# Software-pipelining the expert loop: the second down projection and the spare rows' down projection move one expert group later on all engines

A Trainium2 kernel in raw Bass, reviewed for correctness before it was run.

## The reference

~~~python
import numpy as np
import jax
import jax.numpy as jnp
def _softmax(x, axis=-1):
    return jax.nn.softmax(x, axis=axis)
def _gelu(x):
    return jax.nn.gelu(x, approximate=True)
def _silu(x):
    return jax.nn.silu(x)
def _sigmoid(x):
    return jax.nn.sigmoid(x)
def _layernorm(x, axis=-1, eps=1e-05):
    m = jnp.mean(x, axis=axis, keepdims=True)
    v = jnp.var(x, axis=axis, keepdims=True)
    return (x - m) / jnp.sqrt(v + eps)
def _scatter_add(tgt, idx, src, axis=0):
    return tgt.at[idx].add(src)
def _segment_sum(src, seg, n):
    return jax.ops.segment_sum(src, seg, n)
kernel_name = 'mk_prb_d1_jaxref_r8_febe3a'
def setup_inputs(seed: int=0):
    np.random.seed(seed)
    _w = jnp.asarray
    def _L0_attn_setup():
        import jax, jax.numpy as jnp
        import numpy as np
        D_MODEL = 256
        NUM_HEADS = 16
        D_K = D_MODEL // NUM_HEADS
        SEQ = 256
        BATCH = 2
        THETA = 10000.0
        def _rope_tables(seq_len, d_k, theta, dtype):
            pos = jnp.arange(seq_len, dtype=dtype)[:, None]
            inv = theta ** (-(jnp.arange(0, d_k, 2, dtype=dtype) / d_k))
            ang = pos * inv
            sin = jnp.repeat(jnp.sin(ang), 2, axis=1)
            cos = jnp.repeat(jnp.cos(ang), 2, axis=1)
            return (sin, cos)
        def _apply_rope(x, sin, cos):
            xp = x.reshape(x.shape[:-1] + (x.shape[-1] // 2, 2))
            swapped = jnp.stack((-xp[..., 1], xp[..., 0]), axis=-1).reshape(x.shape)
            return x * cos + swapped * sin
        key = jax.random.key(seed)
        ks = jax.random.split(key, 5)
        s = 1.0 / np.sqrt(D_MODEL)
        return {'x': jax.random.normal(ks[0], (BATCH, SEQ, D_MODEL), jnp.float32), 'wq': jax.random.normal(ks[1], (D_MODEL, D_MODEL), jnp.float32) * s, 'wk': jax.random.normal(ks[2], (D_MODEL, D_MODEL), jnp.float32) * s, 'wv': jax.random.normal(ks[3], (D_MODEL, D_MODEL), jnp.float32) * s, 'wo': jax.random.normal(ks[4], (D_MODEL, D_MODEL), jnp.float32) * s}
    _L0_attn_in = _L0_attn_setup()
    def _L0_ffn_setup():
        import jax, jax.numpy as jnp
        import numpy as np
        B, S, H = (2, 256, 256)
        E, K, I = (64, 8, 96)
        def _moe_forward(hidden_states, gate_weight, w_gate, w_up, w_down):
            b, s, h = hidden_states.shape
            x = hidden_states.reshape(-1, h)
            logits = x.astype(jnp.float32) @ gate_weight.astype(jnp.float32).T
            scores = jax.nn.softmax(logits, axis=-1)
            topk_w, topk_idx = jax.lax.top_k(scores, K)
            topk_w = topk_w / jnp.sum(topk_w, axis=-1, keepdims=True)
            flat_ids = topk_idx.reshape(-1)
            expanded = jnp.repeat(x, K, axis=0)
            order = jnp.argsort(flat_ids)
            sorted_tokens = expanded[order]
            group_sizes = jnp.zeros((E,), jnp.int32).at[flat_ids].add(1)
            g = jax.lax.ragged_dot(sorted_tokens, w_gate, group_sizes)
            u = jax.lax.ragged_dot(sorted_tokens, w_up, group_sizes)
            out = jax.lax.ragged_dot(jax.nn.silu(g) * u, w_down, group_sizes)
            inv = jnp.argsort(order)
            outs = out[inv].reshape(-1, K, h)
            y = jnp.sum(outs * topk_w[:, :, None], axis=1)
            return y.reshape(b, s, h)
        key = jax.random.key(seed)
        k0, k1, k2, k3, k4 = jax.random.split(key, 5)
        hidden_states = jax.random.normal(k0, (B, S, H), dtype=jnp.float32)
        gate_weight = jax.random.normal(k1, (E, H), dtype=jnp.float32) * 0.02
        w_gate = jax.random.normal(k2, (E, H, I), dtype=jnp.float32) * 0.02
        w_up = jax.random.normal(k3, (E, H, I), dtype=jnp.float32) * 0.02
        w_down = jax.random.normal(k4, (E, I, H), dtype=jnp.float32) * 0.02
        return {'hidden_states': hidden_states, 'gate_weight': gate_weight, 'w_gate': w_gate, 'w_up': w_up, 'w_down': w_down}
    _L0_ffn_in = _L0_ffn_setup()
    _d = {'L0_attn_x': _L0_attn_in['x'], 'L0_attn_wq': _L0_attn_in['wq'], 'L0_attn_wk': _L0_attn_in['wk'], 'L0_attn_wv': _L0_attn_in['wv'], 'L0_attn_wo': _L0_attn_in['wo'], 'L0_ffn_gate_weight': _L0_ffn_in['gate_weight'], 'L0_ffn_w_gate': _L0_ffn_in['w_gate'], 'L0_ffn_w_up': _L0_ffn_in['w_up'], 'L0_ffn_w_down': _L0_ffn_in['w_down']}
    _x0 = _d['L0_attn_x']
    _d['L0_attn_x'] = jax.random.normal(jax.random.fold_in(jax.random.key(seed), 1), (1, 1024, 256), dtype=_x0.dtype)
    del _x0
    return _d
def reference(L0_attn_x, L0_attn_wq, L0_attn_wk, L0_attn_wv, L0_attn_wo, L0_ffn_gate_weight, L0_ffn_w_gate, L0_ffn_w_up, L0_ffn_w_down):
    def _L0_attn_ref(x, wq, wk, wv, wo):
        import jax, jax.numpy as jnp
        import numpy as np
        D_MODEL = 256
        NUM_HEADS = 16
        D_K = D_MODEL // NUM_HEADS
        SEQ = 256
        BATCH = 2
        THETA = 10000.0
        def _rope_tables(seq_len, d_k, theta, dtype):
            pos = jnp.arange(seq_len, dtype=dtype)[:, None]
            inv = theta ** (-(jnp.arange(0, d_k, 2, dtype=dtype) / d_k))
            ang = pos * inv
            sin = jnp.repeat(jnp.sin(ang), 2, axis=1)
            cos = jnp.repeat(jnp.cos(ang), 2, axis=1)
            return (sin, cos)
        def _apply_rope(x, sin, cos):
            xp = x.reshape(x.shape[:-1] + (x.shape[-1] // 2, 2))
            swapped = jnp.stack((-xp[..., 1], xp[..., 0]), axis=-1).reshape(x.shape)
            return x * cos + swapped * sin
        B, S, D = x.shape
        H, dk = (NUM_HEADS, D_K)
        q = jnp.einsum('bsd,hkd->bhsk', x, wq.reshape(H, dk, D))
        k = jnp.einsum('bsd,hkd->bhsk', x, wk.reshape(H, dk, D))
        v = jnp.einsum('bsd,hkd->bhsk', x, wv.reshape(H, dk, D))
        sin, cos = _rope_tables(S, dk, THETA, x.dtype)
        q = _apply_rope(q, sin, cos)
        k = _apply_rope(k, sin, cos)
        scores = jnp.einsum('bhqk,bhsk->bhqs', q, k) / jnp.sqrt(jnp.asarray(dk, x.dtype))
        causal = jnp.triu(jnp.ones((S, S), dtype=bool), k=1)
        scores = jnp.where(causal, -jnp.inf, scores)
        attn = jax.nn.softmax(scores, axis=-1)
        out = jnp.einsum('bhqs,bhsv->bqhv', attn, v).reshape(B, S, H * dk)
        return jnp.einsum('bsf,df->bsd', out, wo)
    def _L0_ffn_ref(hidden_states, gate_weight, w_gate, w_up, w_down):
        import jax, jax.numpy as jnp
        import numpy as np
        B, S, H = (2, 256, 256)
        E, K, I = (64, 8, 96)
        def _moe_forward(hidden_states, gate_weight, w_gate, w_up, w_down):
            b, s, h = hidden_states.shape
            x = hidden_states.reshape(-1, h)
            logits = x.astype(jnp.float32) @ gate_weight.astype(jnp.float32).T
            scores = jax.nn.softmax(logits, axis=-1)
            topk_w, topk_idx = jax.lax.top_k(scores, K)
            topk_w = topk_w / jnp.sum(topk_w, axis=-1, keepdims=True)
            flat_ids = topk_idx.reshape(-1)
            expanded = jnp.repeat(x, K, axis=0)
            order = jnp.argsort(flat_ids)
            sorted_tokens = expanded[order]
            group_sizes = jnp.zeros((E,), jnp.int32).at[flat_ids].add(1)
            g = jax.lax.ragged_dot(sorted_tokens, w_gate, group_sizes)
            u = jax.lax.ragged_dot(sorted_tokens, w_up, group_sizes)
            out = jax.lax.ragged_dot(jax.nn.silu(g) * u, w_down, group_sizes)
            inv = jnp.argsort(order)
            outs = out[inv].reshape(-1, K, h)
            y = jnp.sum(outs * topk_w[:, :, None], axis=1)
            return y.reshape(b, s, h)
        return _moe_forward(hidden_states, gate_weight, w_gate, w_up, w_down)
    x = L0_attn_x
    xn = _layernorm(x, axis=-1)
    x = x + _L0_attn_ref(xn, L0_attn_wq, L0_attn_wk, L0_attn_wv, L0_attn_wo) + _L0_ffn_ref(xn, L0_ffn_gate_weight, L0_ffn_w_gate, L0_ffn_w_up, L0_ffn_w_down)
    return x
_drawn_inputs = setup_inputs
def setup_inputs(seed=0):
    import zlib
    import numpy as np
    out = dict(_drawn_inputs(seed))
    spreads = {}
    factors = {'L0_ffn_gate_weight': 8.0, 'L0_ffn_w_gate': 8.0, 'L0_ffn_w_up': 8.0, 'L0_ffn_w_down': 8.0}
    for name, (base, spread) in spreads.items():
        noise = np.random.default_rng([zlib.crc32(name.encode()), seed]).standard_normal(out[name].shape)
        drawn = base * np.exp(spread * noise) if base else spread * noise
        out[name] = jnp.asarray(drawn.astype(out[name].dtype))
    for name, factor in factors.items():
        out[name] = (out[name] * factor).astype(out[name].dtype)
    return out
~~~

## The kernel before

This version passed the check below.

Parts that the change does not touch are left out, as marked.

~~~python
from contextlib import ExitStack
import concourse.bass as bass
from concourse import mybir
F32 = mybir.dt.float32
F32R = mybir.dt.float32r
BF16 = mybir.dt.bfloat16
I32 = mybir.dt.int32
U32 = mybir.dt.uint32
ALU = mybir.AluOpType
ACT = mybir.ActivationFunctionType
AX = mybir.AxisListType
P = 128
N = 1024
D = 256
NT = N // P
DC = D // P
H = 16
DK = D // H
HG = 4
G = H // HG
VW = 32
VC = 20
E = 64
K = 8
I = 96
W_ROW = DC * 2 * I
EXTRA = 32
EXTRA_BITS = 5
CAP = P + EXTRA
EG = 4
NG = E // EG
XR = 272
ID, WEIGHT = D, D + 1
XROWS = N * K + 2 * P
SPILL_UNITS = 2 * P
TURN = 21
SPILL_TURNS = 3
BIG = float(1 << 20)
GBUFS = 4
MASKED = -1.0e30
TAKEN = -3.0e38
EPS = 1e-5
LN_BATCHES = (0, 2, 5, NT)
BOUNDED = "the table is made of experts clamped to E - 1"
B_BANKS, PV_BANK, A_BANKS = (0, 1, 2), 3, (5, 6, 7)
RING, GU_BANKS, EXTRA_BANK = (0, 1, 2), (5, 3), 7
HALF = N // 2
CT = NT // 2
AHEAD = HG * 12
FIRST_STEPS = 6
OUT_START = 12
NEG_LAG = 2
STAGE_DMAS = 5
SLOTS = 3
BEFORE_EXPERTS = 3
def a_units(i):
    if i < CT:
        low, width = [], (i + 1) * P
    else:
        low, width = [((j,), 0, HALF, False) for j in range(HG)], (i + 1 - CT) * P
    heads = min(HG, HALF // width)
    return low + [(tuple(range(j, j + heads)), HALF if i >= CT else 0, width, True) for j in range(0, HG, heads)]
def halves(kt):
    return [(max(kt * P, lo), lo + HALF) for lo in (0, HALF) if kt * P < lo + HALF]
def attention_order():
    stream = []
    for g in range(G):
# ... lines 68 to 70 left out
        for n, i in enumerate(tiles):
            units = a_units(i)
            for u, (heads, _, width, _) in enumerate(units):
                stream.append((len(heads) * width // P, [("max", g, i, u)]))
                if u == min(NEG_LAG, len(units) - 1) and n == CT:
                    stream.append((0, [("neg", g, tiles[0] // CT)]))
                if u == NEG_LAG and n == 0 and g > 1:
# ... lines 78 to 82 left out
    for g in range(-1, G + 1):
        weight = [step + 1 + (step or (NT if g > 0 else 0)) for step in range(NT)]
        for step in range(NT):
            for j in range(HG):
# ... lines 87 to 91 left out
                if g == G - 1 and step * HG + j >= OUT_START:
                    n = step * HG + j - OUT_START
                    here += [("att", n)] if n < NT else []
                    here += [("out", n - 1)] if 1 <= n <= NT else []
                if g < 0:
                    first = HG * CT * (CT + 1) // 2
                    share = first * (j + 1) // HG if step == 0 else \
                        first + (group_work + AHEAD - first) * min(step, FIRST_STEPS) // FIRST_STEPS
                else:
                    share = group_work * (g + 1) + AHEAD + group_work * (
                        sum(weight[:step]) * HG + weight[step] * (j + 1)) // (sum(weight) * HG)
                while stream and (taken < share or stream[0][0] == 0):
                    work, units = stream.pop(0)
                    taken += work
                    here += units
    return at
def ring_order():
    order = [("x", 0, 0), ("x", 0, 1)]
    for n in range(NG):
        for p in range(2):
            order += [("x", n + 1, p)] if n + 1 < NG else []
            order += [("y", n, p)]
    return order
def build(nc, x, cos, sin, w_in, w_out, w_gu, w_down, out):
    ctx = ExitStack()
    with ctx:
        def sb(name, shape, dt=F32):
            return ctx.enter_context(nc.sbuf_tensor(name, shape, dt))
        def sem(name):
            return ctx.enter_context(nc.semaphore(name))
        def dram(name, shape, dt=F32):
            return nc.dram_tensor(name, shape, dt).ap()
        WIN = 3 * D + E
        LUMP = 2 * P
        qk_parts = dram("qk_parts", [2 * D, 2, N])
        xd = dram("expert_rows", [XROWS, XR])
        yd = dram("rank_results", [N * K, D])
        x_sb = sb("x_sb", [P, NT, D])
        rows_sb = [sb(f"rows{a}", [P, NT * XR]) for a in range(2)]
        rows, rows_twin = (r[:, :].rearrange("p (t d) -> p t d", d=XR) for r in rows_sb)
# ... lines 132 to 173 left out
        lane_f = sb("lane_f", [P, 1])
        drop = sb("drop", [P, NG, EG + 1])
        drop_spill = sb("drop_spill", [P, SPILL_UNITS // EG])
        drop_now = sb("drop_now", [P, 1])
# ... lines 178 to 197 left out
        def front_sb(name, shape, dt=F32):
            return front.enter_context(nc.sbuf_tensor(name, shape, dt))
# ... lines 200 to 212 left out
        wdn = [rows_sb[0][:, 0:EG * D], probs_flat[:, at[0]:at[0] + at[1]]]
        xe = [rows_sb[1][:, 0:(EG + 1) * XR], probs_flat[:, at[0] + at[1]:sum(at)]]
        xe = [b.rearrange("p (e d) -> p e d", d=XR) for b in xe]
        same = att_flat[:, 0:NT * E].rearrange("p (t e) -> p t e", e=E)
        slot0 = [sb("qz0", [P, 2, HG, HALF], F32R), sb("kz0", [P, 2, HG, HALF], F32R)]
        second = ExitStack()
        slot1 = [second.enter_context(nc.sbuf_tensor(name, [P, 2, HG, HALF], F32R)) for name in ("qz1", "kz1")]
        second.close()
        work = sb("work", [P, 2 * 2 * HG * HALF])
        xT_size, y_size, h_size = EG * DC * CAP, EG * D, 2 * CAP
        xT = [work[:, b * xT_size:(b + 1) * xT_size].rearrange("p (e c n) -> p e c n", e=EG, c=DC) for b in range(2)]
        y_at = 2 * xT_size
        y_sb = [work[:, y_at + b * y_size:y_at + (b + 1) * y_size] for b in range(2)]
        yx_at = y_at + 2 * y_size
        yx_sb = [work[:, yx_at + b * D:yx_at + (b + 1) * D] for b in range(2)]
        h_at = yx_at + 2 * D
        def hidden_part(n):
            return work[0:I, h_at + n * h_size:h_at + (n + 1) * h_size].rearrange("p (e n) -> p e n", e=2)
        th, sg, hh = ([hidden_part(2 * a + p) for p in range(2)] for a in range(3))
        spill_th, spill_sg, spill_h = (work[0:I, h_at + 2 * a * h_size:h_at + 2 * a * h_size + EG * EXTRA]
                                       .rearrange("p (e n) -> p e n", e=EG) for a in range(3))
        gathered = [work[:, b * K * D:(b + 1) * K * D].rearrange("p (k d) -> p k d", d=D) for b in range(GBUFS)]
        third = ExitStack()
        part_hi = third.enter_context(nc.sbuf_tensor("part_hi", [P, 2, 4, LUMP], F32R))
        part_lo = third.enter_context(nc.sbuf_tensor("part_lo", [P, 2, 4, LUMP], F32R))
        third.close()
        slot2 = [sb("qz2", [P, 2, HG, HALF], F32R), sb("kz2", [P, 2, HG, HALF], F32R)]
        qz = [slot0[0], slot1[0], slot2[0]]
        kz = [slot0[1], slot1[1], slot2[1]]
        ps = ctx.enter_context(nc.psum_tensor("ps", [P, 8, 512], F32))
        s_x = [sem(f"x_loaded{t}") for t in range(NT)]
        s_wqk = sem("qk_weights_loaded")
        s_wload = sem("weights_loaded")
        s_rope_tab = sem("rope_tables_loaded")
        s_const = sem("constants_ready")
        s_pchain = sem("pool_chain")
        s_vchain = sem("vector_chain")
# ... lines 250 to 308 left out
        s_Xe = [sem(f"pair_xT_ready{p}") for p in range(2)]
        s_Xxe = sem("spare_xT_ready")
        s_gu = sem("pair_gate_up")
        s_th = sem("pair_tanh")
        s_sg = sem("pair_silu")
        s_h = sem("pair_hidden")
        s_dn = sem("pair_down")
        s_dnx = sem("spare_down")
        s_ye = sem("pair_result")
        s_yxe = sem("spare_result")
# ... lines 319 to 335 left out
        CONSTS = 11
        SPILL_LOADS = 16 * 3 * EG
        CLEARS = (4, 4, 2)
# ... lines 339 to 358 left out
        def wait_ring(eng, kind, n, p):
            turn = ring_no[(kind, n, p)] - len(RING)
            if turn >= 0:
                was, m, q = ring[turn]
                eng.wait_ge(s_Xe[q], m + 1) if was == "x" else eng.wait_ge(s_ye, 2 * m + q + 1)
        def gate_up_banks(p):
            return ps[0:I, GU_BANKS[p]:GU_BANKS[p] + 2, :]
# ... lines 366 to 376 left out
        def _(sp):
# ... lines 378 to 428 left out
            def load_rows(n):
# ... lines 430 to 433 left out
                for e in range(EG):
                    sp.dma_start(xe[b][e * EXTRA:(e + 1) * EXTRA, EG, :],
                                 xd[bass.ds(at[e] + P, EXTRA), :]).then_inc(s_xx[b], 16)
            def stage_last():
                sp.wait_ge(s_bp, b_no(0, 0, HG - 1) + 1)
# ... lines 439 to 461 left out
            def load_spill(s):
                v = registers(table_gi[0:1, bass.ds(s * EG, EG), :], N * K)
                for e in range(EG):
# ... lines 465 to 472 left out
                    sp.dma_start(xe[0][e * EXTRA:(e + 1) * EXTRA, EG, :],
                                 xd[bass.ds(v[3 * e + 2], EXTRA), :]).then_inc(s_spill, 16)
            for n in range(NG):
                sp.wait_ge(s_gu, 2 * n + 2)
# ... lines 477 to 487 left out
                if n + 3 < NG:
                    load_rows(n + 3)
                sp.wait_ge(s_dn, 2 * n + 2)
                sp.wait_ge(s_dnx, n + 1)
                if n + 2 < NG:
                    load_down(n + 2)
# ... lines 494 to 502 left out
            for b in range(2):
                sp.wait_ge(s_ysc[b], 16 * (EG + 1) * NG // 2)
            sp.wait_ge(s_ssc, more * (16 * TURN) + 16)
            sp.sem_inc(s_all, 1)
# ... lines 507 to 514 left out
        def _(pool):
# ... lines 516 to 596 left out
            for n in range(NG):
                b = n % 2
                pool.wait_ge(s_dst, 2 * n + 2)
                for p in range(2):
                    pool.wait_ge(s_ye, 2 * n + p + 1)
                    for e in (2 * p, 2 * p + 1):
                        scatter(y_sb[b][:, e * D:(e + 1) * D], dst[:, n % 4, e:e + 1], s_ysc[b])
                pool.wait_ge(s_yxe, n + 1)
                scatter(yx_sb[b], dst[:, n % 4, EG:EG + 1], s_ysc[b])
            def spill_group(s):
# ... lines 607 to 621 left out
        def _(act):
# ... lines 623 to 678 left out
            def att_out(g):
# ... lines 680 to 682 left out
                act.activation(att_raw[:, :], ps[:, PV_BANK:PV_BANK + 2, :].rearrange("p a b -> p (a b)"),
                               ACT.Copy).then_inc(s_acc, 1)
            def tanh(n, p, width):
                act.wait_ge(s_gu, n * 2 + p + 1)
                act.activation(th[p][:, :, 0:width], gate_up_banks(p)[:, :, 0:width], ACT.Tanh,
                               scale=0.5).then_inc(s_th, 1)
            def xT_pair(n):
# ... lines 690 to 692 left out
                act.activation(xT[n % 2][:, 0:2, :, 0:P],
                               ring_bank("x", n, 0).rearrange("p (e c n) -> p e c n", e=2, c=DC),
                               ACT.Copy).then_inc(s_Xe[0], 1)
            def result(n, p):
                b = n % 2
                act.wait_ge(s_dn, n * 2 + p + 1)
                if p == 0:
                    act.wait_ge(s_dst, 2 * n + 2)
# ... lines 701 to 707 left out
                last.then_inc(s_ye, 1)
            def spare_result(n):
                act.wait_ge(s_dnx, n + 1)
                act.activation(yx_sb[n % 2], ps[:, EXTRA_BANK, D:2 * D], ACT.Copy,
                               scale=w_slot[:, n % 4, EG:EG + 1]).then_inc(s_yxe, 1)
            def spill_group(s):
                act.wait_ge(s_sgu, s + 1)
                act.activation(spill_th, ps[0:I, GU_BANKS[0], 0:2 * EG * EXTRA].rearrange("p (e w n) -> p e w n", e=EG, w=2)
                               [:, :, 0, :], ACT.Tanh, scale=0.5).then_inc(s_sth, 1)
                act.wait_ge(s_sdn, s + 1)
                act.wait_ge(s_sdst, s * 2 + 2)
                if isinstance(s, int):
                    act.wait_ge(s_ysc[0], 16 * (EG + 1) * NG // 2)
                else:
                    act.wait_ge(s_ssc, s * 16)
                act.activation(yx_sb[0], ps[:, EXTRA_BANK, D:2 * D], ACT.Copy,
                               scale=w_slot[:, 0, EG:EG + 1]).then_inc(s_sye, 1)
            def experts():
                xT_pair(0)
                for n in range(NG):
                    tanh(n, 0, CAP)
                    tanh(n, 1, CAP)
                    if n + 1 < NG:
                        xT_pair(n + 1)
                    result(n, 0)
                    result(n, 1)
                    spare_result(n)
                spill_group(0)
                act.wait_ge(s_table, 2)
                more = load_more(act)
                loop_groups(act, more, spill_group)
            for g in range(G):
                if g == BEFORE_EXPERTS:
                    att_out(g - 1)
                    experts()
                for step in range(NT):
                    for j in range(HG):
                        exps(g, step, j)
                    if g > 0 and step == 0 and g != BEFORE_EXPERTS:
                        att_out(g - 1)
            att_out(G - 1)
            for q in range(2):
                act.wait_ge(s_aT, q + 1)
                act.activation(attT[:, q * HALF:(q + 1) * HALF], ps[:, q, :], ACT.Copy).then_inc(s_aTe, 1)
        @block.tensor
        def _(pe):
# ... lines 754 to 797 left out
            def counts():
# ... lines 799 to 801 left out
                for t in range(NT):
                    for s in range(t + 1):
                        last = pe.matmul(ps[:, 4, t * E:(t + 1) * E], before_b[:, :] if s == t else ones_b[:, :],
                                         chosen[:, s, :], start=(s == 0), stop=(s == t))
                last.then_inc(s_cnt, 1)
# ... lines 807 to 813 left out
            def max_scores(g, i, u):
                heads, lo, width, diagonal = a_units(i)[u]
                if u == 0:
                    for c in range(1 if g == 0 and i < CT else 2):
                        pe.wait_ge(s_staged[g % SLOTS][c], 16 * STAGE_DMAS * (g // SLOTS + 1))
                    pe.wait_ge(s_clear[g % SLOTS], CLEARS[g % SLOTS])
# ... lines 820 to 828 left out
            def neg_transpose(g, c):
                bank = a_free(("neg", g, c))
                if c == 1:
                    pe.wait_ge(s_mx, g + 1)
                else:
                    pe.wait_ge(s_ad, a_no[("max", g, 0, 0)] + 1)
                pe.transpose(bank[0:HG * CT, 0:P], mx[:, g % 2, c, :, :].rearrange("p h i -> p (h i)"),
# ... lines 836 to 884 left out
                pe.transpose(bank[:, 0:P], att[:, t, 0:P], ident[:, :]).then_inc(s_ap, 1)
            def out_first(t):
                bank = a_free(("out", t))
                pe.wait_ge(s_ad, a_no[("att", t)] + 1)
                pe.matmul(bank[:, 0:D], attT_first[:, t * P:(t + 1) * P], w_out_sb[:, 0, :],
                          start=True, stop=True).then_inc(s_ap, 1)
            def transpose_pair(n, p):
                if p == 0:
                    pe.wait_ge(s_xm[n % 2], 16 * EG * (n // 2 + 1))
                wait_ring(pe, "x", n, p)
                bank = ring_bank("x", n, p)
                for e in range(2):
                    for c in range(DC):
                        last = pe.transpose(bank[:, (2 * e + c) * P:(2 * e + c + 1) * P],
                                            xe[n % 2][:, 2 * p + e, c * P:(c + 1) * P], ident[:, :])
                last.then_inc(s_X, 1)
            def transpose_spare(n):
                pe.wait_ge(s_xx[n % 2], 16 * EG * (n // 2 + 1))
                if n >= 2:
                    pe.wait_ge(s_yxe, n - 1)
                for c in range(DC):
                    last = pe.transpose(ps[:, EXTRA_BANK, c * P:(c + 1) * P],
                                        xe[n % 2][:, EG, c * P:(c + 1) * P], ident[:, :])
                last.then_inc(s_Xx, 1)
            def gate_up(n, p):
                b = n % 2
                pe.wait_ge(s_Xe[p], n + 1)
                if p == 0:
                    pe.wait_ge(s_Xxe, n + 1)
                    pe.wait_ge(s_wg[b], 16 * (n // 2 + 1))
                if n >= 1:
                    pe.wait_ge(s_h, n * 2 + (p - 1))
                for e in range(2):
                    bank = ps[0:I, GU_BANKS[p] + e, :]
                    for w in range(2):
                        for c in range(DC):
                            at = (2 * p + e) * W_ROW + (2 * c + w) * I
                            last = pe.matmul(bank[:, w * CAP:(w + 1) * CAP], wgu[b][:, at:at + I],
                                             xT[b][:, 2 * p + e, c, :], start=(c == 0), stop=(c == DC - 1))
                last.then_inc(s_gu, 1)
            def down(n, p):
                pe.wait_ge(s_h, n * 2 + p + 1)
                wait_ring(pe, "y", n, p)
                bank = ring_bank("y", n, p)
                for e in range(2):
                    last = pe.matmul(bank[:, e * D:(e + 1) * D], hh[p][:, e, 0:P],
                                     wdn[n % 2][0:I, (2 * p + e) * D:(2 * p + e + 1) * D], start=True, stop=True)
                last.then_inc(s_dn, 1)
            def spare_down(n):
                pe.wait_ge(s_Xxe, min(n + 2, NG))
                for e in range(EG):
                    last = pe.matmul(ps[EXTRA * e:EXTRA * (e + 1), EXTRA_BANK, D:2 * D], hh[e // 2][:, e % 2, P:CAP],
                                     wdn[n % 2][0:I, e * D:(e + 1) * D], start=True, stop=True, skip_group_check=True)
                last.then_inc(s_dnx, 1)
            def spill_group(s):
                if isinstance(s, int):
                    pe.wait_ge(s_spill, SPILL_LOADS)
                    pe.wait_ge(s_yxe, NG)
                    pe.wait_ge(s_h, 2 * NG)
                else:
                    pe.wait_ge(s_spill, s * (SPILL_LOADS + 16) + SPILL_LOADS)
                    pe.wait_ge(s_sye, s)
                for c in range(DC):
                    last = pe.transpose(ps[:, EXTRA_BANK, c * P:(c + 1) * P], xe[0][:, EG, c * P:(c + 1) * P], ident[:, :])
                last.then_inc(s_sX, 1)
                pe.wait_ge(s_sXe, s + 1)
                for e in range(EG):
                    for w in range(2):
                        at_bank = (2 * e + w) * EXTRA
                        for c in range(DC):
                            at = e * W_ROW + (2 * c + w) * I
                            last = pe.matmul(ps[0:I, GU_BANKS[0], at_bank:at_bank + EXTRA], wgu[0][:, at:at + I],
                                             xT[0][:, e, c, P:CAP], start=(c == 0), stop=(c == DC - 1),
                                             skip_group_check=True)
                last.then_inc(s_sgu, 1)
                pe.wait_ge(s_sh, s + 1)
                for e in range(EG):
                    last = pe.matmul(ps[EXTRA * e:EXTRA * (e + 1), EXTRA_BANK, D:2 * D], spill_h[:, e, :],
                                     wdn[0][0:I, e * D:(e + 1) * D], start=True, stop=True, skip_group_check=True)
                last.then_inc(s_sdn, 1)
            def experts():
                pe.wait_ge(s_ad, a_before)
                transpose_pair(0, 0)
                transpose_pair(0, 1)
                transpose_spare(0)
                pe.wait_ge(s_acc, BEFORE_EXPERTS)
                for n in range(NG):
                    gate_up(n, 0)
                    gate_up(n, 1)
                    if n + 1 < NG:
                        transpose_pair(n + 1, 0)
                        transpose_spare(n + 1)
                    pe.wait_ge(s_wd[n % 2], 16 * (n // 2 + 1))
                    down(n, 0)
                    if n + 1 < NG:
                        transpose_pair(n + 1, 1)
                    down(n, 1)
                    spare_down(n)
                spill_group(0)
                pe.wait_ge(s_table, 2)
                more = load_more(pe)
                loop_groups(pe, more, spill_group)
                pe.wait_ge(s_ye, 2 * NG)
                pe.wait_ge(s_sye, more * TURN + 1)
            make = {"max": max_scores, "neg": neg_transpose, "post": post, "table": spread_columns,
                    "att": att_transpose, "out": out_first}
            for g in range(-1, G + 1):
                if g == BEFORE_EXPERTS:
                    for half in range(2):
                        pv(g - 1, NT - 1, half)
                    experts()
                for step in range(NT):
                    kt = NT - 1 - step
                    if step == 0 and 0 <= g < G:
                        pe.wait_ge(s_negd[g % SLOTS][1], 32 * (g // SLOTS + 1))
                    if kt == CT - 1 and 0 <= g < G:
# ... lines 1001 to 1024 left out
        def _(dve):
# ... lines 1026 to 1035 left out
            def normalise(t):
                dve.wait_ge(s_rstd, sum(t >= border for border in LN_BATCHES))
                dve.tensor_scalar(rows[:, t, 0:D], x_sb[:, t, :], moments[:, t, 0:1], rstd[:, t:t + 1],
                                  ALU.subtract, ALU.mult).then_inc(s_xn, 1)
            def rotate(t):
                dve.wait_ge(s_proj, t + 1)
# ... lines 1042 to 1047 left out
                dve.tensor_tensor(rope_c[:, t % 2, :].rearrange("p (h c) -> p h c", c=DK), qk, table(cos_sb),
                                  ALU.mult).then_inc(s_rope, 1)
                for odd in range(2):
                    dve.tensor_tensor(rope_s[:, t % 2, :].rearrange("p (h c) -> p h c", c=DK)[:, :, odd::2],
                                      qk[:, :, 1 - odd::2], table(sin_sb)[:, :, odd::2], ALU.mult).then_inc(s_rope, 1)
            def lo_out(t):
                m = t // 2
# ... lines 1055 to 1116 left out
            def weights_of_rank(k):
# ... lines 1118 to 1121 left out
                dve.scalar_tensor_tensor(meta[:, :, k, 1], w_now[:, :], 0.5, top_r[:, :],
                                         ALU.mult, ALU.mult).then_inc(s_w, 1)
                dve.wait_ge(s_w, k + 1)
            weights()
            weights_of_rank(0)
            def drops():
# ... lines 1128 to 1131 left out
                dve.tensor_scalar(drop[:, :, 0:EG], cnt[:, :].rearrange("p (n e) -> p n e", e=EG), part[:, 0:1], BIG,
                                  ALU.is_le, ALU.mult).then_inc(s_drop, 1)
                for e in range(EG):
                    q = slice(e * EXTRA, (e + 1) * EXTRA)
                    dve.tensor_scalar(drop[q, :, EG], cnt[q, e::EG], lane[q, 1:2], BIG,
                                      ALU.is_le, ALU.mult).then_inc(s_drop, 1)
            def spill_counts():
                link(dve.tensor_scalar(n_i[:, 0, :], cnt[:, :], float(CAP), float(EXTRA - 1 - CAP), ALU.max, ALU.add))
                link(dve.tensor_scalar(n_i[:, 1, :], n_i[:, 0, :], EXTRA_BITS, None, ALU.arith_shift_right))
                link(dve.tensor_scalar(n_e[:, :], n_i[:, 1, :], float(EXTRA), None, ALU.mult))
                link(dve.tensor_tensor_scan(vectors[:, 1, :], ones[:, 0:E], n_e[:, :], 0.0, ALU.mult, ALU.add))
                link(dve.tensor_tensor(vectors[:, 0, :], vectors[:, 1, :], n_e[:, :], ALU.subtract))
                link(dve.scalar_tensor_tensor(vectors[:, 2, :], first_row[:, :], float(CAP - 1), vectors[:, 0, :],
                                              ALU.add, ALU.subtract))
                link(dve.scalar_tensor_tensor(vectors[:, 3, :], cnt[:, :], float(-CAP), vectors[:, 0, :],
                                              ALU.add, ALU.add))
                for turn in range(SPILL_TURNS):
# ... lines 1149 to 1153 left out
            def spill_units():
                link(dve.tensor_tensor(picked, vectors[:, :, :], ident[:, 0:E].rearrange("p (a e) -> p a e", a=1)
                                       .to_broadcast([P, 4, E]), ALU.mult))
                link(dve.tensor_reduce(columns[:, :], picked, AX.X, ALU.add))
                link(dve.tensor_scalar(rest, unit_at[:, :], columns[:, 1:2], None, ALU.is_ge))
                link(dve.scalar_tensor_tensor(inside, unit_at[:, :], columns[:, 0:1], rest, ALU.is_ge, ALU.subtract))
                for a, column in enumerate((part[:, 0:1], columns[:, 2:3], columns[:, 3:4])):
                    last = dve.tensor_scalar(spread[:, a * SPILL_UNITS:(a + 1) * SPILL_UNITS], inside, column, None, ALU.mult)
                last.then_inc(s_spread, 1)
            def tables(q):
# ... lines 1164 to 1166 left out
                if q == 0:
# ... lines 1168 to 1171 left out
                    dve.tensor_tensor(table_gi[0:1, :, 2], bank[0:1, n:2 * n], unit_at[0:1, :], ALU.add).then_inc(s_table, 1)
                else:
                    link(dve.tensor_tensor(rest, bank[:, 0:n], unit_at[:, :], ALU.subtract))
                    for e in range(EG):
                        r = slice(e * EXTRA, (e + 1) * EXTRA)
                        link(dve.tensor_scalar(drop_spill[r, :], rest[r, e::EG], lane[r, 0:1], BIG, ALU.is_le, ALU.mult))
                    link(dve.tensor_copy(drop_now[:, :], drop_spill[:, 0:1]))
                    dve.sem_inc(s_table, 1)
                dve.wait_ge(s_table, q + 1)
                dve.sem_inc(s_ad, 1)
            def use_max(g, i, u):
# ... lines 1183 to 1186 left out
                dve.wait_ge(s_ap, a_no[unit] + 1)
                best = mx[:, g % 2, i // CT, here, i % CT] if diagonal else mx_low[:, g % 2, here, i % CT]
                dve.tensor_reduce(best, bank, AX.X, ALU.max).then_inc(s_ad, 1)
                if i == CT and u == len(a_units(i)) - 1:
# ... lines 1191 to 1193 left out
            def use_neg(g, c):
                unit = ("neg", g, c)
                dve.wait_ge(s_ap, a_no[unit] + 1)
                bank = a_bank(unit)[0:HG * CT, 0:P]
                link(dve.tensor_scalar(neg_hi[:, g % 2, c, :], bank, -1.0, None, ALU.mult))
                dve.scalar_tensor_tensor(neg_lo[:, g % 2, c, :], bank, -1.0, neg_hi[:, g % 2, c, :].bitcast(F32),
                                         ALU.mult, ALU.subtract).then_inc(s_neg, 1)
                dve.wait_ge(s_neg, neg_order.index((g, c)) + 1)
                dve.sem_inc(s_ad, 1)
            def use_post(g, q):
# ... lines 1204 to 1207 left out
                dve.tensor_tensor(
                    att[:, 4 * q:4 * q + 4, g * HG * DK:(g + 1) * HG * DK].rearrange("p t (h c) -> p t h c", c=DK),
                    bank[:, :, :, 0:DK],
                    rec[:, :, :].rearrange("p t (h a) -> p t h a", a=1).to_broadcast([P, 4, HG, DK]),
                    ALU.mult).then_inc(s_att, 1)
                dve.wait_ge(s_att, 2 * g + q + 1)
                dve.sem_inc(s_ad, 1)
            def use_att(t):
                unit = ("att", t)
                if t == 0:
                    dve.wait_ge(s_scat[0], 16 * NT * K // 2)
                dve.wait_ge(s_ap, a_no[unit] + 1)
                dve.tensor_copy(attT_first[:, t * P:(t + 1) * P], a_bank(unit)[:, 0:P]).then_inc(s_ad, 1)
            def use_out(t):
                unit = ("out", t)
                dve.wait_ge(s_ap, a_no[unit] + 1)
                dve.tensor_tensor(x_sb[:, t, :], a_bank(unit)[:, 0:D], x_sb[:, t, :], ALU.add).then_inc(s_ad, 1)
            def hidden(n, p):
                dve.wait_ge(s_th, n * 2 + p + 1)
                if n >= 1:
                    dve.wait_ge(s_dn, 2 * n + p - 1)
                    dve.wait_ge(s_dnx, n)
                bank = gate_up_banks(p)
                dve.scalar_tensor_tensor(sg[p][:, :, :], th[p][:, :, :], 1.0, bank[:, :, 0:CAP],
                                         ALU.add, ALU.mult).then_inc(s_sg, 1)
                dve.wait_ge(s_sg, n * 2 + p + 1)
                dve.tensor_tensor(hh[p][:, :, :], sg[p][:, :, :], bank[:, :, CAP:2 * CAP], ALU.mult).then_inc(s_h, 1)
            def xT_pair(n):
                dve.wait_ge(s_X, n * 2 + 2)
                if n >= 2:
                    dve.wait_ge(s_gu, 2 * n - 2)
                dve.tensor_copy(xT[n % 2][:, 2:4, :, 0:P], ring_bank("x", n, 1)
                                .rearrange("p (e c n) -> p e c n", e=2, c=DC)).then_inc(s_Xe[1], 1)
            def xT_spare(n):
                dve.wait_ge(s_Xx, n + 1)
                if n >= 2:
                    dve.wait_ge(s_gu, 2 * n - 2)
                dve.tensor_copy(xT[n % 2][:, :, :, P:CAP].rearrange("p e c n -> p c e n"),
                                ps[:, EXTRA_BANK, 0:D].rearrange("p (c e n) -> p c e n", c=DC, e=EG)).then_inc(s_Xxe, 1)
            def address(n):
                if n == 0:
                    dve.wait_ge(s_drop, EG + 1)
                dve.wait_ge(s_xm[n % 2], 16 * EG * (n // 2 + 1))
                dve.wait_ge(s_xx[n % 2], 16 * EG * (n // 2 + 1))
                if n >= 4:
# ... lines 1253 to 1255 left out
            def spill_group(s):
                dve.wait_ge(s_sX, s + 1)
                dve.tensor_copy(xT[0][:, :, :, P:CAP].rearrange("p e c n -> p c e n"),
                                ps[:, EXTRA_BANK, 0:D].rearrange("p (c e n) -> p c e n", c=DC, e=EG)).then_inc(s_sXe, 1)
                if isinstance(s, int):
                    dve.wait_ge(s_spill, SPILL_LOADS)
                    dve.wait_ge(s_ysc[0], 16 * (EG + 1) * NG // 2)
                else:
                    dve.wait_ge(s_spill, s * (SPILL_LOADS + 16) + SPILL_LOADS)
                    dve.wait_ge(s_ssc, s * 16)
                dve.tensor_tensor(dst[:, 0, EG:EG + 1], xe[0][:, EG, ID:ID + 1], drop_now[:, :], ALU.add).then_inc(s_sdst, 1)
                dve.tensor_copy(w_slot[:, 0, EG:EG + 1], xe[0][:, EG, WEIGHT:WEIGHT + 1]).then_inc(s_sdst, 1)
                dve.wait_ge(s_sth, s + 1)
                bank = ps[0:I, GU_BANKS[0], 0:2 * EG * EXTRA].rearrange("p (e w n) -> p e w n", e=EG, w=2)
                if isinstance(s, int):
                    dve.wait_ge(s_dnx, NG)
                dve.scalar_tensor_tensor(spill_sg, spill_th, 1.0, bank[:, :, 0, :], ALU.add, ALU.mult).then_inc(s_ssg, 1)
                dve.wait_ge(s_ssg, s + 1)
                dve.tensor_tensor(spill_h, spill_sg, bank[:, :, 1, :], ALU.mult).then_inc(s_sh, 1)
            def experts():
                address(0)
                xT_pair(0)
                xT_spare(0)
                for n in range(NG):
                    hidden(n, 0)
                    hidden(n, 1)
                    if n + 1 < NG:
                        address(n + 1)
                        xT_spare(n + 1)
                        xT_pair(n + 1)
                spill_group(0)
                dve.wait_ge(s_table, 2)
                more = load_more(dve)
                loop_groups(dve, more, spill_group)
            def combine(t):
                dve.wait_ge(s_g[t % GBUFS], 16 * (t // GBUFS + 1))
                if t >= 1:
                    dve.wait_ge(s_comb, t)
                dve.tensor_reduce(y_sum, gathered[t % GBUFS].rearrange("p k d -> p d k"), AX.X, ALU.add).then_inc(s_sum, 1)
                dve.wait_ge(s_sum, t + 1)
                dve.tensor_tensor(x_sb[:, t, :], x_sb[:, t, :], y_sum, ALU.add).then_inc(s_comb, 1)
                dve.wait_ge(s_comb, t + 1)
            prepare = {(0, 0): drops, (0, 3): spill_counts, (0, 4): spill_units}
            combine_at = {(3, 4): 0, (3, 6): 1}
            use = {"att": use_att, "out": use_out, "table": tables, "max": use_max, "neg": use_neg, "post": use_post}
            for g in range(-1, G + 1):
                if g == BEFORE_EXPERTS:
                    experts()
# ... lines 1304 to 1321 left out
def kernel(**inputs):
# ... lines 1323 to 1329 left out
    sin = np.repeat(np.sin(ang), 2, axis=1).astype(f32) * np.tile(np.array([-1, 1], f32), DK // 2)
# ... lines 1331 to 1334 left out
    gu = np.concatenate([a["L0_ffn_w_gate"], a["L0_ffn_w_up"]], 2)
    gu = gu.reshape(NG, EG, DC, P, 2 * I).transpose(0, 3, 1, 2, 4).reshape(NG, P, EG, DC * 2 * I)
    down = a["L0_ffn_w_down"].reshape(NG, EG, I, D).transpose(0, 2, 1, 3)
    arrays = {
        "x": a["L0_attn_x"].reshape(N, D), "cos": by_tile(cos), "sin": by_tile(sin), "w_in": w_in,
        "w_out": a["L0_attn_wo"].T, "w_gu": gu, "w_down": down,
    }
    arrays = {k: np.ascontiguousarray(v) for k, v in arrays.items()}
    nc = bacc.Bacc("TRN2", target_bir_lowering=False, num_devices=1)
    args = [nc.dram_tensor(k, v.shape, mybir.dt.from_np(v.dtype), kind="ExternalInput").ap() for k, v in arrays.items()]
    out = nc.dram_tensor("out", (N, D), F32, kind="ExternalOutput").ap()
# ... lines 1346 to 1349 left out
~~~

## The change

The expert loop is skewed so that TensorE need not wait for the hidden activations of a pair just before using them: `down(n, 1)` and `spare_down(n)` now run inside group n+1, `down(n, 1)` between the two gate/up halves and `spare_down(n)` after them. The hidden tiles `hh` are double-buffered by group parity to allow this. The PSUM ring order, the ScalarE and VectorE program orders and the semaphore thresholds on `s_yxe`, `s_Xxe`, `s_dn` and `s_dnx` are shifted by one group to match.

~~~diff
--- before.py
+++ after.py
@@ -106,12 +106,13 @@
                     here += units
     return at
 def ring_order():
     order = [("x", 0, 0), ("x", 0, 1)]
-    for n in range(NG):
-        for p in range(2):
-            order += [("x", n + 1, p)] if n + 1 < NG else []
-            order += [("y", n, p)]
+    for n in range(NG + 1):
+        order += [("x", n + 1, 0)] if n + 1 < NG else []
+        order += [("y", n - 1, 1)] if n >= 1 else []
+        order += [("y", n, 0)] if n < NG else []
+        order += [("x", n + 1, 1)] if n + 1 < NG else []
     return order
 def build(nc, x, cos, sin, w_in, w_out, w_gu, w_down, out):
     ctx = ExitStack()
     with ctx:
@@ -227,9 +228,9 @@
         yx_sb = [work[:, yx_at + b * D:yx_at + (b + 1) * D] for b in range(2)]
         h_at = yx_at + 2 * D
         def hidden_part(n):
             return work[0:I, h_at + n * h_size:h_at + (n + 1) * h_size].rearrange("p (e n) -> p e n", e=2)
-        th, sg, hh = ([hidden_part(2 * a + p) for p in range(2)] for a in range(3))
+        th, sg, *hh = ([hidden_part(2 * a + p) for p in range(2)] for a in range(4))
         spill_th, spill_sg, spill_h = (work[0:I, h_at + 2 * a * h_size:h_at + 2 * a * h_size + EG * EXTRA]
                                        .rearrange("p (e n) -> p e n", e=EG) for a in range(3))
         gathered = [work[:, b * K * D:(b + 1) * K * D].rearrange("p (k d) -> p k d", d=D) for b in range(GBUFS)]
         third = ExitStack()
@@ -725,14 +726,18 @@
             def experts():
                 xT_pair(0)
                 for n in range(NG):
                     tanh(n, 0, CAP)
-                    tanh(n, 1, CAP)
                     if n + 1 < NG:
                         xT_pair(n + 1)
+                    if n >= 1:
+                        result(n - 1, 1)
+                    tanh(n, 1, CAP)
+                    if n >= 1:
+                        spare_result(n - 1)
                     result(n, 0)
-                    result(n, 1)
-                    spare_result(n)
+                result(NG - 1, 1)
+                spare_result(NG - 1)
                 spill_group(0)
                 act.wait_ge(s_table, 2)
                 more = load_more(act)
                 loop_groups(act, more, spill_group)
@@ -899,10 +904,10 @@
                                             xe[n % 2][:, 2 * p + e, c * P:(c + 1) * P], ident[:, :])
                 last.then_inc(s_X, 1)
             def transpose_spare(n):
                 pe.wait_ge(s_xx[n % 2], 16 * EG * (n // 2 + 1))
-                if n >= 2:
-                    pe.wait_ge(s_yxe, n - 1)
+                if n >= 3:
+                    pe.wait_ge(s_yxe, n - 2)
                 for c in range(DC):
                     last = pe.transpose(ps[:, EXTRA_BANK, c * P:(c + 1) * P],
                                         xe[n % 2][:, EG, c * P:(c + 1) * P], ident[:, :])
                 last.then_inc(s_Xx, 1)
@@ -926,15 +931,15 @@
                 pe.wait_ge(s_h, n * 2 + p + 1)
                 wait_ring(pe, "y", n, p)
                 bank = ring_bank("y", n, p)
                 for e in range(2):
-                    last = pe.matmul(bank[:, e * D:(e + 1) * D], hh[p][:, e, 0:P],
+                    last = pe.matmul(bank[:, e * D:(e + 1) * D], hh[n % 2][p][:, e, 0:P],
                                      wdn[n % 2][0:I, (2 * p + e) * D:(2 * p + e + 1) * D], start=True, stop=True)
                 last.then_inc(s_dn, 1)
             def spare_down(n):
-                pe.wait_ge(s_Xxe, min(n + 2, NG))
+                pe.wait_ge(s_Xxe, min(n + 3, NG))
                 for e in range(EG):
-                    last = pe.matmul(ps[EXTRA * e:EXTRA * (e + 1), EXTRA_BANK, D:2 * D], hh[e // 2][:, e % 2, P:CAP],
+                    last = pe.matmul(ps[EXTRA * e:EXTRA * (e + 1), EXTRA_BANK, D:2 * D], hh[n % 2][e // 2][:, e % 2, P:CAP],
                                      wdn[n % 2][0:I, e * D:(e + 1) * D], start=True, stop=True, skip_group_check=True)
                 last.then_inc(s_dnx, 1)
             def spill_group(s):
                 if isinstance(s, int):
@@ -969,18 +974,22 @@
                 transpose_spare(0)
                 pe.wait_ge(s_acc, BEFORE_EXPERTS)
                 for n in range(NG):
                     gate_up(n, 0)
-                    gate_up(n, 1)
                     if n + 1 < NG:
                         transpose_pair(n + 1, 0)
                         transpose_spare(n + 1)
+                    if n >= 1:
+                        down(n - 1, 1)
+                    gate_up(n, 1)
+                    if n >= 1:
+                        spare_down(n - 1)
                     pe.wait_ge(s_wd[n % 2], 16 * (n // 2 + 1))
                     down(n, 0)
                     if n + 1 < NG:
                         transpose_pair(n + 1, 1)
-                    down(n, 1)
-                    spare_down(n)
+                down(NG - 1, 1)
+                spare_down(NG - 1)
                 spill_group(0)
                 pe.wait_ge(s_table, 2)
                 more = load_more(pe)
                 loop_groups(pe, more, spill_group)
@@ -1223,16 +1232,16 @@
                 dve.wait_ge(s_ap, a_no[unit] + 1)
                 dve.tensor_tensor(x_sb[:, t, :], a_bank(unit)[:, 0:D], x_sb[:, t, :], ALU.add).then_inc(s_ad, 1)
             def hidden(n, p):
                 dve.wait_ge(s_th, n * 2 + p + 1)
-                if n >= 1:
-                    dve.wait_ge(s_dn, 2 * n + p - 1)
-                    dve.wait_ge(s_dnx, n)
+                if n >= 2:
+                    dve.wait_ge(s_dn, 2 * n + p - 3)
+                    dve.wait_ge(s_dnx, n - 1)
                 bank = gate_up_banks(p)
                 dve.scalar_tensor_tensor(sg[p][:, :, :], th[p][:, :, :], 1.0, bank[:, :, 0:CAP],
                                          ALU.add, ALU.mult).then_inc(s_sg, 1)
                 dve.wait_ge(s_sg, n * 2 + p + 1)
-                dve.tensor_tensor(hh[p][:, :, :], sg[p][:, :, :], bank[:, :, CAP:2 * CAP], ALU.mult).then_inc(s_h, 1)
+                dve.tensor_tensor(hh[n % 2][p][:, :, :], sg[p][:, :, :], bank[:, :, CAP:2 * CAP], ALU.mult).then_inc(s_h, 1)
             def xT_pair(n):
                 dve.wait_ge(s_X, n * 2 + 2)
                 if n >= 2:
                     dve.wait_ge(s_gu, 2 * n - 2)
@@ -1277,12 +1286,13 @@
                 xT_pair(0)
                 xT_spare(0)
                 for n in range(NG):
                     hidden(n, 0)
-                    hidden(n, 1)
                     if n + 1 < NG:
                         address(n + 1)
                         xT_spare(n + 1)
+                    hidden(n, 1)
+                    if n + 1 < NG:
                         xT_pair(n + 1)
                 spill_group(0)
                 dve.wait_ge(s_table, 2)
                 more = load_more(dve)
~~~

## The check

The check is the build for the chip, then a run in the instruction-level simulator with its race detector on. The run must end, and the outputs must be finite and agree with the reference within bounds. The ways it can end:

A. it passes
B. a data race: two accesses to the same memory (SBUF, PSUM or DRAM) that nothing orders, a PSUM bank conflict among them
C. a semaphore race: a wait that different increments can meet, or an increment or clear that is not ordered with a wait and can change what the wait sees
D. deadlock or hang: instructions wait on each other for ever, whether the build finds the cycle, the simulator stops, or the run times out
E. NaN or inf turns up in an output or on the way
F. wrong values: finite, but they differ from the reference by more than the check allows
G. a read of memory that was never written or still holds another tile's data, or an access out of bounds
H. the build refuses the kernel: no space, an operand or instruction that the hardware rules do not allow, or a check of the builder such as low-precision accumulation
I. the chip stops the program with an error

## The review, before the run

**SBUF for `hh`.** `h_at` = 2·1280 + 2·1024 + 2·256 = 5120. Eight parts of 320 end at 7680, inside the 8192 columns of `work`. Parts 6 and 7 lie over old `qz1`/`kz1` bytes, whose last PE reads precede the expert matmuls in program order. `spill_h` is part 4, i.e. `hh[0][0]`; `dve.wait_ge(s_dnx, NG)` covers it. Safe.

**`hh` reuse.** `hidden(n, p)` waits `s_dn` ≥ 2n+p−3, which is `down(n-2, p)`, and `s_dnx` ≥ n−1, which is `spare_down(n-2)`. Both counts are exact. `th` and `sg` are ordered through `s_h` → `gate_up` → `s_gu` → `tanh`.

**Ring banks 0–2.** PE order is x(n+1,0), y(n−1,1), y(n,0), x(n+1,1), then a final y(15,1). `ring_order` yields the same 64 entries. `result` calls stay in order on ScalarE, so `s_ye` = 2m+q+1 still names the right result. Safe.

**Gate/up banks.** `gate_up(n, p)` waits `s_h` ≥ 2n+p−1, which is `hidden(n-1, p)`. Safe.

**Deadlock.** `spare_down(n-1)` needs `xT_spare(n+1)`, which needs `hidden(n, 0)`, `address(n+1)` and `transpose_spare(n+1)`. All can finish before that point. SP's `s_dn`/`s_dnx` waits now resolve in PE trip n+1, while that trip uses weights and rows that SP fetches ahead of those waits. No cycle found. `y_sb` and `yx_sb` reuse still follows the earlier `result(n, 0)`.

**EXTRA_BANK (bank 7), least trusted.** Columns 0:D take the spare transposes. Columns D:2D take `spare_down`, read by ScalarE in `spare_result`.

Transposes against VectorE are safe: `gate_up(n, 0)` waits `s_Xxe` ≥ n+1 before `transpose_spare(n+1)`.

`spare_down(n)` itself waits only on `s_h` (via `down`) and `pe.wait_ge(s_Xxe, min(n + 3, NG))`. What protects `spare_result(n-1)` from being overwritten is the wait in the transpose just before it. `transpose_spare(n+2)` waits `s_yxe` ≥ n. This works through n = 13, where `transpose_spare(15)` waits for 13.

At the tail there is no `transpose_spare(16)`:

- `spare_down(14)`, PE trip 15, needs `spare_result(13)`, i.e. `s_yxe` ≥ 14. The last `s_yxe` wait was 13. ScalarE trip 14 runs `tanh(14,1)`, `spare_result(13)`, `result(14,0)`. PE's other waits reach at most `s_h` ≥ 30 (`hidden(14,1)`, fed by `tanh(14,1)`). y(14,1) is ring entry 61, so it waits on entry 58, y(13,1): `s_ye` ≥ 28. `s_Xe[0]` and `s_Xxe` at 16 also come from work ahead of `spare_result(13)`, and `s_Xe[1]` at 16 comes from VectorE work that is ordered after ScalarE only through `tanh(14,1)`. No shown edge covers it.
- `spare_down(15)` needs `spare_result(14)`, i.e. `s_yxe` ≥ 15. ScalarE trip 15 runs `tanh(15,1)` and then `spare_result(14)`. PE waits `s_h` ≥ 32, which proves only `tanh(15,1)`. y(15,0) waits `s_ye` ≥ 29, and y(15,1) waits `s_Xe[1]` ≥ 16. `spare_down(15)` waits `s_Xxe` ≥ 16, long since met. Nothing orders the read before the overwrite.

The old code had no direct wait for the last group either. There `spare_result(14)` preceded `tanh(15, ·)` on ScalarE, so `s_th` → `hidden` → `s_h` → `down(15, 1)` ordered it. Moving `spare_result(n-1)` behind `tanh(n, 1)` removes that path.

In time, VectorE's two `hidden(15,1)` instructions probably give ScalarE room to finish, so values would likely be right. A detector that follows semaphore edges still sees a PE write and a ScalarE read of the same PSUM columns unordered. The Trainium skill's PSUM page requires such accesses to be guarded per bank and quadrant. `pe.wait_ge(s_yxe, n)` at the top of `spare_down` would close it.

**Spill group.** It waits `s_yxe` ≥ NG, too late to help.

**Numerics.** Arithmetic, dtypes and shapes are unchanged.

Chances: A 8%, B 84%, C 2%, D 3%, E 0.5%, F 1%, G 0.5%, H 1%, I 0%.

Forecast: B.

## The result

The version failed with a data race.

~~~text
PsumBankConflict: PSUM bank conflict (core 0): PE WRITE(ps) and the earlier Activation READ(ps) both use PSUM bank 7, partitions 0-31, and nothing orders them: the earlier instruction is Activation instruction #313 and engine PE is only synchronized with Activation instructions through #312. Two engines may not access one 2048-byte PSUM bank within the same 32-partition quadrant at the same time, reads included and whether or not their bytes overlap (here partitions 0-127 on Activation and 0-31 on PE): the bank is one single-ported RAM per partition and the hardware does not arbitrate. On trn2 the NEFF runs to completion and NRT reports TRAINIUM_NC_ERROR_TYPE_PSUM_COLLISION (NRT_EXEC_COMPLETED_WITH_ERR, code 1004), a colliding read can return corrupted data and a colliding Activation or DVE write is mostly dropped; measured for every pairing of a PE write, an Activation read or write and a DVE read or write in one block, clean across quadrants and across banks. Order the two with a semaphore wait, or put them on different banks. (neuron-cc's scheduler fences such pairs, in a pass concourse does not run; Tile serializes the accesses to each PSUM bank.)
Prior Instruction I-2892 : ACT Activation wait:S[spare_down]>=14 out=[dt.float32@work_set+4864:[[8192, 128], [1, 256]]] in=[dt.float32@ps_set+3840:[[4096, 128], [1, 256]], 0, dt.float32@w_slot_set+9:[[20, 128], [1, 1]], 0] func=ActivationFunctionType.Copy  update:S[spare_result]++1
Current Instruction I-5259 :  PE Matmult wait:S[spare_xT_ready]>=16 out=[dt.float32@ps_set+3840:[[4096, 32], [1, 256]]] in=[dt.float32@rows0_set:[[2176, 96], [1, 256]], dt.float32@work_set+6528:[[8192, 96], [1, 32]]] start_tensor_calc=True stop_tensor_calc=True tile_size=(128, 32) tile_position=(0, 0) 
~~~

## The repair

A later version passed the same check. Against the failing version:

~~~diff
--- before.py
+++ after.py
@@ -931,18 +931,20 @@
                 pe.wait_ge(s_h, n * 2 + p + 1)
                 wait_ring(pe, "y", n, p)
                 bank = ring_bank("y", n, p)
                 for e in range(2):
                     last = pe.matmul(bank[:, e * D:(e + 1) * D], hh[n % 2][p][:, e, 0:P],
                                      wdn[n % 2][0:I, (2 * p + e) * D:(2 * p + e + 1) * D], start=True, stop=True)
                 last.then_inc(s_dn, 1)
             def spare_down(n):
                 pe.wait_ge(s_Xxe, min(n + 3, NG))
+                if n >= 1:
+                    pe.wait_ge(s_yxe, n)
                 for e in range(EG):
                     last = pe.matmul(ps[EXTRA * e:EXTRA * (e + 1), EXTRA_BANK, D:2 * D], hh[n % 2][e // 2][:, e % 2, P:CAP],
                                      wdn[n % 2][0:I, e * D:(e + 1) * D], start=True, stop=True, skip_group_check=True)
                 last.then_inc(s_dnx, 1)
             def spill_group(s):
                 if isinstance(s, int):
                     pe.wait_ge(s_spill, SPILL_LOADS)
                     pe.wait_ge(s_yxe, NG)
                     pe.wait_ge(s_h, 2 * NG)
~~~

## Why

**The fault.** PSUM bank 7 is `EXTRA_BANK`. Its columns D:2D are written by `spare_down` on TensorE and read by `spare_result` on ScalarE. Each `spare_down(n)` must therefore come after `spare_result(n-1)`. In the failing version `spare_down` itself waits only on `pe.wait_ge(s_Xxe, min(n + 3, NG))`, whose count comes from VectorE's spare copies, not from that read.

The order came from another function. `transpose_spare(m)` waits for `s_yxe` ≥ m − 2 when m ≥ 3. In PE order `transpose_spare(n+2)` stands in trip n+1, ahead of `spare_down(n)` in the same trip. Its wait for `s_yxe` ≥ n covers `spare_result(n-1)`. That chain holds up to n = 13, where `transpose_spare(15)` waits for 13. In trip 15 the guard `if n + 1 < NG:` is false, no `transpose_spare(16)` exists, and `spare_down(14)` has lost its cover.

**The message, counted out.** The read waits `S[spare_down]>=14`. `spare_result(n)` waits for n+1, so n = 13. Its scale operand is at w_slot column 9 = (13 % 4)·5 + 4, which agrees.

The write reads `hh` at work column 6528. With `h_at` = 5120 that is 4·320 + 128, the spare columns of `hh[0][0]`, so n is even. Its wait of 16 = min(n + 3, 16) needs n ≥ 13, so n = 14 and e = 0. Both instructions address ps column 3840 = 7·512 + 256. They use the same bytes of the bank, so this is a write-after-read hazard as well as a bank conflict.

**Why nothing else orders them.** ScalarE's trip 14 runs `tanh(14,1)`, then `spare_result(13)`, then `result(14,0)`. Before `spare_down(14)`, PE waits `s_h` ≥ 30, which proves `hidden(14,1)` and hence `tanh(14,1)`. The ring wait of `down(14,1)` is `s_ye` ≥ 28, which is the earlier `result(13,1)`. The instruction after `tanh(14,1)`, `spare_result(13)`, stays unproven. This fits "synchronized with Activation instructions through #312" while the read is #313. A wait that would prove it, `s_ye` ≥ 29 in `down(15,0)`, comes after `spare_down(14)` in PE order.

Before the change, `transpose_spare(15)` waited `s_yxe` ≥ 14 and covered the pair directly. The last pair was covered because `spare_result(14)` preceded `tanh(15, ·)` on ScalarE. The skew loosened the first and reversed the second. Keeping the old threshold would not have worked: `spare_result(13)` needs `spare_down(13)`, which now follows `transpose_spare(15)` in PE order, so PE would wait on itself (not run).

By the same count `spare_down(15)` is unordered against `spare_result(14)`: `s_h` ≥ 32 proves ScalarE only through `tanh(15,1)`. The message shows only the first pair, so this second one is reasoned from the code and not confirmed by a run.

**The repair.** The only lines added are `if n >= 1:` and `pe.wait_ge(s_yxe, n)` in `spare_down`. They place `spare_result(n-1)` before the first matmul that overwrites its input. This is a cure, since the semaphore is incremented by the reading instruction itself. For n ≤ 13 the wait repeats what `transpose_spare` already gave; for n = 14 and 15 it is the needed edge. It makes no cycle: `spare_result(n-1)` needs `tanh(n,1)`, hence `gate_up(n,1)`, and both that and `spare_down(n-1)` stand ahead of `spare_down(n)` on PE. The passing run agrees.

The `hh` buffers, the ring order and the other thresholds were left as they were and are not the cause. The evidence does not settle how close in time the two accesses come, or whether any value would have been wrong.

## On a chip

It could do harm: the Trainium skill's PSUM page says the hardware does not arbitrate two engines on one bank and quadrant, raises a collision error with status 1004, and lets colliding reads return wrong data. A late read could also pick up group 14's sums in place of group 13's, since the bytes are the same. Whether the two would overlap in time on a chip is shown by nothing here.

## The review in hindsight

The review was right in letter and in place. The deciding step was to follow the borrowed guard to its last trip: "At the tail there is no `transpose_spare(16)`". It then named the exact pair in the message, `spare_down(14)` against `spare_result(13)`, and checked PE's other waits (`s_h` ≥ 30, `s_ye` ≥ 28) before calling the pair unordered. Its suggested wait, `pe.wait_ge(s_yxe, n)` at the top of `spare_down`, is the repair; the added `if n >= 1` only skips a wait for zero.

One weak sentence: "In time, VectorE's two `hidden(15,1)` instructions probably give ScalarE room to finish, so values would likely be right." It is a guess about timing, and it speaks only of the `spare_down(15)` pair, not of the pair the tool reported first. The forecast did not rest on it.

## What to carry to other kernels

When a loop is skewed so that work moves one trip later, find for each buffer which wait protects its next overwrite. If that wait sits in another step, check that the step still runs in the last trips, where an `n + 1 < NG` guard drops it. Moving a reader behind another instruction on its own engine can also break an order that came through that instruction's semaphore. Putting the wait in the function that overwrites the PSUM bank frees it from a neighbour that a guard may drop; its threshold, and whether it can deadlock, must still be checked again whenever the loop order changes.
